# A change to a kernel

A Trainium2 kernel in Tile. Each change is traced through the code before it is run; then its result is given, and at the end why.

## The kernel

This version passes the check below. Parts that the changes do not touch are left out, as marked.

~~~python
from contextlib import ExitStack
import concourse.bass as bass
import concourse.tile as tile
from concourse import mybir
from concourse._compat import with_exitstack
from concourse.bass import ts
from concourse.masks import make_identity
F32 = mybir.dt.float32
AF = mybir.ActivationFunctionType
ALU = mybir.AluOpType
AX = mybir.AxisListType
PSUM = bass.MemoryType.PSUM
P = 128
B = 8
L = 512
E = 256
KC = E // P
TC = L // P
NS = 16
CG = P // NS
UNITS = E // CG
QR = 4
KCONV = 4
R = 64
FF = 4 * E
FC = FF // P
H = 16
DH = E // H
HP = 32
HG = P // HP
G = H // HG
EPS = 1e-5
_VECS = [
# ... lines 34 to 47 left out
_ROWS = ["ln1_g", "ln1_b", "ffn_b2"]
# ... lines 49 to 51 left out
def layernorm_stats(cx, x, name):
    nc = cx.nc
    st = cx.small.tile([P, TC, 6], F32, tag="st", name=f"st_{name}")
    mv = cx.small.tile([P, TC, 2], F32, tag="mv", name=f"mv_{name}")
    for c in range(TC):
        nc.vector.bn_stats(st[:, c, :], x[:, c, :])
    for c in range(TC):
        nc.vector.bn_aggr(mv[:, c, :], st[:, c, :])
    return mv, inv_sqrt(cx, mv[:, :, 1], 1.0, name)
def inv_sqrt(cx, v, scale, name):
    nc = cx.nc
    ve = cx.small.tile([P, TC], F32, tag="ve", name=f"ve_{name}")
    r = cx.small.tile([P, TC], F32, tag="rs", name=f"rs_{name}")
    nc.vector.tensor_scalar(ve, v, scale, EPS, ALU.mult, ALU.add)
    nc.gpsimd.tensor_tensor(r, ve, cx.neg_half[:, :TC], ALU.pow)
    return r
def normalize(cx, out, x, mv, r):
    for c in range(TC):
        cx.nc.vector.tensor_scalar(
            out[c], x[:, c, :], mv[:, c, 0:1], r[:, c : c + 1], ALU.subtract, ALU.mult
        )
def shift(cx, mv, r, name):
    nb = cx.small.tile([P, TC], F32, tag="nb", name=f"nb_{name}")
    cx.nc.vector.scalar_tensor_tensor(nb, mv[:, :, 0], -1.0, r, ALU.mult, ALU.mult)
    return nb
def normalize_act(cx, out, x, r, nb):
    for c in range(TC):
        cx.nc.scalar.activation(
            out[:, c, :], x[:, c, :], AF.Identity, bias=nb[:, c : c + 1], scale=r[:, c : c + 1]
        )
def to_channels(cx, src, k, tag, name, bufs=None):
    ps = cx.psum.tile([P, L], F32, tag=tag, name=name, bufs=bufs)
    for c in range(TC):
        cx.nc.tensor.transpose(ps[:, ts(c, P)], src[:, c, ts(k, P)], cx.ident)
    return ps
def load_a(cx, w):
# ... lines 88 to 90 left out
    a.in_proj = pool.tile([P, KC, 2 * E], F32, name="w_in")
    nc.sync.dma_start(a.in_proj, w["in_proj"].rearrange("(k p) m -> p k m", p=P))
    nc.sync.dma_start(cx.X[1], w["x"][1].rearrange("(c p) d -> p c d", p=P))
    a.x_proj = pool.tile([P, KC, R + 2 * NS], F32, name="w_x")
    nc.sync.dma_start(a.x_proj, w["x_proj"].rearrange("(k p) m -> p k m", p=P))
    a.dt_proj = pool.tile([R, E], F32, name="w_dt")
    nc.sync.dma_start(a.dt_proj, w["dt_proj"])
    a.out_proj = pool.tile([P, KC, E], F32, name="w_op")
    nc.sync.dma_start(a.out_proj, w["out_proj"].rearrange("(k p) m -> p k m", p=P))
    a.w1 = pool.tile([P, KC, FF], F32, name="w_1")
    nc.sync.dma_start(a.w1, w["w1"].rearrange("(k p) m -> p k m", p=P))
    a.w2 = pool.tile([P, FC, E], F32, name="w_2")
    nc.sync.dma_start(a.w2, w["w2"].rearrange("(k p) m -> p k m", p=P))
    for b in (2, 3, 4):
        nc.sync.dma_start(cx.X[b], w["x"][b].rearrange("(c p) d -> p c d", p=P))
    nc.gpsimd.dma_start(cx.gw, w["gates"].rearrange("g (k p) m -> p g k m", p=P))
    nc.vector.tensor_scalar_mul(cx.gw[:, 4:], cx.gw[:, 4:], 0.5)
    a.A = pool.tile([P, UNITS], F32, name="neg_a")
    nc.scalar.activation(a.A, cx.v["A_log"], AF.Exp)
    nc.vector.tensor_scalar_mul(a.A, a.A, -1.0)
    a.sum = pool.tile([P, QR, HP], F32, name="sum")
# ... lines 112 to 120 left out
def mamba_in(cx, a, t, b):
    nc, v = cx.nc, cx.v
    n = f"a{b}"
    def stats():
        t.x = cx.X[b]
        st = cx.small.tile([P, TC, 6], F32, tag="st", name=f"st_{n}")
        t.mv = cx.small.tile([P, TC, 2], F32, tag="mv_in", bufs=2, name=f"mv_{n}")
        for c in range(TC):
            nc.vector.bn_stats(st[:, c, :], t.x[:, c, :])
        for c in range(TC):
            nc.vector.bn_aggr(t.mv[:, c, :], st[:, c, :])
        ve = cx.small.tile([P, 2, TC], F32, tag="ve2", bufs=2, name=f"ve_{n}")
        t.r = cx.small.tile([P, 2, TC], F32, tag="rs2", bufs=2, name=f"rs_{n}")
        nc.vector.tensor_scalar(ve[:, 0, :], t.mv[:, :, 1], 1.0, EPS, ALU.mult, ALU.add)
        nc.vector.tensor_scalar(
            ve[:, 1, :], t.mv[:, :, 1], 1.0 + EPS, EPS * EPS, ALU.mult, ALU.add
        )
        nc.gpsimd.tensor_tensor(
            t.r.rearrange("p i c -> p (i c)"),
            ve.rearrange("p i c -> p (i c)"),
            cx.neg_half,
            ALU.pow,
        )
    def center():
        t.nb = cx.small.tile([P, TC], F32, tag="nb_u", bufs=2, name=f"nb_u_{n}")
        nc.vector.scalar_tensor_tensor(
            t.nb, t.mv[:, :, 0], -1.0, t.r[:, 0, :], ALU.mult, ALU.mult
        )
        nb = shift(cx, t.mv, t.r[:, 1, :], n)
        t.h = cx.tok.tile([P, TC, E], F32, tag="h", name=f"h_{n}")
        normalize_act(cx, t.h, t.x, t.r[:, 1, :], nb)
    def affine():
        nc.vector.tensor_mul(t.h, t.h, cx.rows3["ln1_g"])
        nc.vector.tensor_add(t.h, t.h, cx.rows3["ln1_b"])
    def square():
        t.ms = cx.small.tile([P, TC], F32, tag="ms", name=f"ms_{n}")
        sq = cx.ch.tile([P, E], F32, tag="sq", bufs=1, name=f"sq_{n}")
        for c in range(TC):
            nc.scalar.activation(sq, t.h[:, c, :], AF.Square, accum_out=t.ms[:, c : c + 1])
    def rms():
        t.rms = inv_sqrt(cx, t.ms, 1.0 / E, f"{n}_r")
    def residual():
        t.u = cx.tok.tile([P, TC, E], F32, tag="u", bufs=3, name=f"u_{n}")
        normalize_act(cx, t.u, t.x, t.r[:, 0, :], t.nb)
        nc.vector.tensor_add(t.u, t.u, t.h)
    def scale():
        for c in range(TC):
            nc.scalar.activation(
                t.h[:, c, :], t.h[:, c, :], AF.Copy, scale=t.rms[:, c : c + 1]
            )
        t.hT = cx.ch.tile([P, KC, L], F32, tag="T", bufs=3, name=f"hT_{n}")
        t.xi = cx.ch.tile([P, KC, KCONV - 1 + L], F32, tag="xi", bufs=1, name=f"xi_{n}")
        t.xc = cx.ch.tile([P, KC, L], F32, tag="xc", name=f"xc_{n}")
        t.zs = cx.ch.tile([P, KC, L], F32, tag="zs", name=f"zs_{n}")
        nc.gpsimd.memset(t.xi[:, :, 0 : KCONV - 1], 0.0)
    def turn(k):
        ps = to_channels(cx, t.h, k, "mm", f"ps_hT_{n}_{k}")
        nc.scalar.activation(t.hT[:, k, :], ps, AF.Copy, scale=v["rms_w"][:, k : k + 1])
    def proj(m):
        ps = cx.psum.tile([P, L], F32, tag="mm", name=f"ps_in_{n}_{m}")
# ... lines 181 to 195 left out
    def conv(k):
        for j in range(KCONV - 1):
            nc.vector.scalar_tensor_tensor(
                t.xc[:, k, :],
                t.xi[:, k, j : j + L],
                v["conv_w"][:, k * KCONV + j : k * KCONV + j + 1],
                t.xc[:, k, :],
                ALU.mult,
                ALU.add,
            )
    def silu_z():
        for k, ps in enumerate(t.z):
            nc.scalar.activation(t.zs[:, k, :], ps, AF.Silu)
    def silu_x():
        nc.scalar.activation(t.xc, t.xc, AF.Silu)
    def xproj():
        ps = cx.psum.tile([P, L], F32, tag="mm", name=f"ps_x_{n}")
# ... lines 213 to 220 left out
        t.dbc = cx.ch.tile([R + 2 * NS, L], F32, tag="dbc", bufs=1, name=f"dbc_{n}")
        nc.scalar.copy(t.dbc, ps[: R + 2 * NS, :])
        t.bc_d = cx.dram.tile([2 * NS, L], F32, tag="bc", name=f"bc_{n}")
        nc.sync.dma_start(t.bc_d, t.dbc[R : R + 2 * NS, :])
        t.dl = cx.ch.tile([P, KC, L], F32, tag="dl", bufs=1, name=f"dl_{n}")
        t.e = cx.tok.tile([P, KC, L], F32, tag="h", name=f"e_{n}")
    def dt(m):
        ps = cx.psum.tile([P, L], F32, tag="mm", name=f"ps_dt_{n}_{m}")
        nc.tensor.matmul(ps, a.dt_proj[:, ts(m, P)], t.dbc[:R, :], start=True, stop=True)
        bias = v["dt_b"][:, m : m + 1]
        nc.scalar.activation(t.dl[:, m, :], ps, AF.Relu, bias=bias)
        nc.scalar.activation(t.e[:, m, :], ps, AF.Abs, bias=bias)
    def rows():
        t.B = cx.bcast.tile([P, L], F32, tag="B", name=f"B_{n}")
        t.C = cx.bcast.tile([P, L], F32, tag="C", name=f"C_{n}")
        for i, to in enumerate((t.B, t.C)):
            nc.sync.dma_start(
                to, t.bc_d[i * NS : (i + 1) * NS, :].unsqueeze(0).to_broadcast([CG, NS, L])
            )
    def soft_exp():
        t.w = cx.tok.tile([P, KC, L], F32, tag="h", name=f"w_{n}")
        nc.scalar.activation(t.e, t.e, AF.Exp, scale=-1.0)
        nc.scalar.activation(t.w, t.e, AF.Identity, bias=cx.one)
    def soft_ln():
        t.ln = cx.ch.tile([P, KC, L], F32, tag="ln", bufs=1, name=f"ln_{n}")
        nc.scalar.activation(t.ln, t.w, AF.Ln)
    def soft():
        nc.vector.scalar_tensor_tensor(t.w, t.w, -1.0, t.e, ALU.add, ALU.subtract)
        nc.vector.tensor_add(t.dl, t.dl, t.ln)
        nc.vector.tensor_sub(t.dl, t.dl, t.w)
    def inputs():
        dx = cx.ch.tile([P, KC, L], F32, tag="dx", bufs=1, name=f"dx_{n}")
        nc.vector.tensor_mul(dx, t.dl, t.xc)
        for what, tile_ in (("dl", t.dl), ("dx", dx)):
            d = cx.dram.tile([KC, P, L], F32, tag=what, name=f"{what}_dram_{n}")
            nc.sync.dma_start(d.rearrange("k p l -> p k l"), tile_)
            setattr(t, what + "_d", d)
    pieces = {
        f.__name__: f
        for f in (
            stats, center, affine, square, rms, residual, scale, silu_z, silu_x, xproj, rows,
            soft_exp, soft_ln, soft, inputs,
        )
    }
    for name, f, count in (("turn", turn, KC), ("proj", proj, 2 * KC), ("conv", conv, KC), ("dt", dt, KC)):
# ... lines 266 to 268 left out
def unit_channels(u):
    return u // 16, u % 4, u // 4 % 4
def load_unit(cx, t, b, u, what):
    k, j, r = unit_channels(u)
    pair = getattr(t, what + "_rep")
    if u % 2 == 0:
        pair[u // 2] = cx.rep.tile(
            [P, 2, L], F32, tag=what, bufs=3 if what == "dl" else 2, name=f"{what}_rep_a{b}_{u}"
        )
    c0 = j * HP + r * CG
    src = getattr(t, what + "_d")[k, c0 : c0 + CG, :]
    cx.nc.sync.dma_start(
        pair[u // 2][:, u % 2, :], src.unsqueeze(1).to_broadcast([CG, NS, L])
    )
def decay(cx, a, t, b, u):
    t.da[u] = cx.psum.tile([P, L], F32, tag="da", bufs=3, name=f"da_a{b}_{u}")
    cx.nc.scalar.activation(
        t.da[u], t.dl_rep[u // 2][:, u % 2, :], AF.Exp, scale=a.A[:, u : u + 1]
    )
def increments(cx, t, b, pair):
    t.bx[pair] = cx.scan.tile([P, 2, L], F32, tag="bx", bufs=2, name=f"bx_a{b}_{pair}")
    cx.nc.gpsimd.tensor_mul(
        t.bx[pair], t.dx_rep[pair], t.B.unsqueeze(1).to_broadcast([P, 2, L])
    )
def scan_unit(cx, t, b, u):
    hs = cx.psum.tile([P, L], F32, tag="hs", bufs=1, name=f"hs_a{b}_{u}")
    cx.nc.vector.tensor_tensor_scan(hs, t.da[u], t.bx[u // 2][:, u % 2, :], 0.0, ALU.mult, ALU.add)
    t.hc[u] = cx.scan.tile([P, L], F32, tag="hc", bufs=5, name=f"hc_a{b}_{u}")
    cx.nc.vector.tensor_mul(t.hc[u], hs, t.C)
def sum_states(cx, a, t, b, quad):
    k, r = quad // QR, quad % QR
    if r == 0:
        t.y[k] = cx.psum.tile([P, L], F32, tag=f"y{k}", bufs=1, name=f"y_a{b}_{k}")
    for j in range(4):
        cx.nc.tensor.matmul(
            t.y[k][head(j), :],
            a.sum[:, r, :],
            t.hc[4 * quad + j],
            start=(r == 0),
            stop=(r == QR - 1),
        )
def mamba_out(cx, a, t, b):
    nc, v = cx.nc, cx.v
    n = f"o{b}"
    def gate_out(k):
        nc.vector.scalar_tensor_tensor(
            t.xc[:, k, :], t.xc[:, k, :], v["D"][:, k : k + 1], t.y[k], ALU.mult, ALU.add
        )
        nc.vector.tensor_mul(t.zs[:, k, :], t.zs[:, k, :], t.xc[:, k, :])
    def proj(i):
        c0 = 2 * i
        ps = cx.psum.tile([P, 2, E], F32, tag="mm", name=f"ps_op_{n}_{c0}")
# ... lines 321 to 329 left out
        nc.vector.tensor_add(t.u[:, c0 : c0 + 2, :], t.u[:, c0 : c0 + 2, :], ps)
    def bias():
        nc.gpsimd.tensor_add(t.x, t.x, cx.rows3["ffn_b2"])
    def residual():
        nc.gpsimd.tensor_add(t.x, t.x, t.u)
    def stats():
        t.mv2, t.r2 = layernorm_stats(cx, t.u, n)
    def norm():
        t.un = cx.tok.tile([P, TC, E], F32, tag="h", name=f"un_{n}")
        normalize_act(cx, t.un, t.u, t.r2, shift(cx, t.mv2, t.r2, n))
        t.h2 = cx.ch.tile([P, KC, L], F32, tag="T", bufs=3, name=f"h2_{n}")
    def turn(k):
        ps = to_channels(cx, t.un, k, "mm", f"ps_h2_{n}_{k}")
        nc.scalar.activation(
            t.h2[:, k, :],
            ps,
            AF.Identity,
            bias=v["b2"][:, k : k + 1],
            scale=v["g2"][:, k : k + 1],
        )
    def up(i):
        half, m0 = i // 4, i % 4 * 2
        if m0 == 0:
            t.f = cx.ch.tile([P, FC, L // 2], F32, tag="f", bufs=1, name=f"f_{n}_{half}")
        ps = cx.psum.tile([P, 2, L // 2], F32, tag="mm", name=f"ps_f_{n}_{i}")
# ... lines 355 to 370 left out
    def down(c):
        ps = cx.psum.tile([P, E], F32, tag="mm", name=f"ps_f2_{n}_{c}")
        for m in range(FC):
            nc.tensor.matmul(
                ps,
                t.f[:, m, ts(c % 2, P)],
                a.w2[:, m, :],
                start=(m == 0),
                stop=(m == FC - 1),
            )
        nc.vector.tensor_add(t.x[:, c, :], t.x[:, c, :], ps)
    pieces = {f.__name__: f for f in (bias, residual, stats, norm)}
    for name, f, count in (
        ("gate", gate_out, KC), ("proj", proj, 2), ("turn", turn, KC), ("up", up, 8), ("down", down, TC),
# ... lines 385 to 388 left out
GATES = (("f", 0.5), ("i", 0.5), ("g", 1.0))
WO = 3
def first_state(cx, name):
    s = cx.state.tile([P, KC, L], F32, tag="c", name=f"c_{name}_in")
    for k in range(KC):
        cx.nc.vector.tensor_copy(
            s[:, k, :], cx.twice_c[:, k : k + 1].to_broadcast([P, L])
        )
    return s
def gate(cx, n, g, m, xT, s, act, tag):
    nc = cx.nc
    ps = cx.psum.tile([P, L], F32, tag=tag, name=f"ps_{GATES[g][0]}{m}_{n}")
    for at, rhs in ((g, xT), (4 + g, s)):
# ... lines 402 to 410 left out
        act, ps, AF.Tanh, bias=cx.gate_b[:, g * KC + m : g * KC + m + 1], scale=GATES[g][1]
    )
def recurrent_step(cx, d, b, tok, tok_tag, ch, ch_tag):
# ... lines 414 to 416 left out
    def stats():
        t.x = cx.X[b]
        t.mv, t.r = layernorm_stats(cx, t.x, n)
    def norm():
        t.xn = tok.tile([P, TC, E], F32, tag=tok_tag, name=f"xn_{n}")
        normalize_act(cx, t.xn, t.x, t.r, shift(cx, t.mv, t.r, n))
    def turn(k):
        if k == 0:
            t.xT = ch.tile([P, KC, L], F32, tag=ch_tag[0], bufs=ch_tag[1], name=f"xT_{n}")
        ps = to_channels(cx, t.xn, k, cx.fill, f"ps_xT_{n}_{k}")
        nc.scalar.copy(t.xT[:, k, :], ps)
        if k == KC - 1 and d.keep:
            d.xT[b] = cx.xdram.tile([P, KC, L], F32, tag=f"xT{b}", name=f"xT_dram_{n}")
            nc.sync.dma_start(d.xT[b], t.xT)
    def product(g, m):
        if g == 0:
            t.act = [
                cx.tmp.tile([P, L], F32, tag=f"act_{what}", name=f"act_{what}{m}_{n}")
                for what, _ in GATES
            ]
        gate(cx, n, g, m, t.xT, d.s, t.act[g], cx.fill)
    def update(m):
        if m == 0:
            t.s = cx.state.tile([P, KC, L], F32, tag="c", name=f"c_{n}")
        f, i, g = t.act
        for what, by in ((f, d.s[:, m, :]), (i, g)):
            nc.vector.scalar_tensor_tensor(what, what, 1.0, by, ALU.add, ALU.mult)
        nc.vector.scalar_tensor_tensor(t.s[:, m, :], f, 0.5, i, ALU.mult, ALU.add)
        if m == KC - 1:
            d.s = t.s
    def output(i):
        if i == 0:
            t.pre = tok.tile([P, TC, E], F32, tag="pre", bufs=1, name=f"pre_{n}")
        ps = cx.psum.tile([P, 2, E], F32, tag=cx.fill, name=f"ps_o_{n}_{i}")
        for j in range(2):
            for k in range(KC):
                nc.tensor.matmul(
                    ps[:, j, :],
                    t.xT[:, k, ts(2 * i + j, P)],
                    cx.gw[:, WO, k, :],
                    start=(k == 0),
                    stop=(k == KC - 1),
                )
        nc.scalar.copy(t.pre[:, 2 * i : 2 * i + 2, :], ps)
        if i == 1:
            d.pre[b] = cx.xdram.tile([P, TC, E], F32, tag=f"pre{b}", name=f"pre_dram_{n}")
            nc.sync.dma_start(d.pre[b], t.pre)
    pieces = {f.__name__: f for f in (stats, norm)}
    for name, f, count in (("turn", turn, KC), ("update", update, KC), ("output", output, 2)):
# ... lines 466 to 471 left out
def state_output(cx, name, s, tag):
    nc = cx.nc
    cu = cx.out.tile([P, TC, E], F32, name=f"cu_{name}")
    for i in range(2):
        ps_c = cx.psum.tile([P, 2, E], F32, tag=tag, name=f"ps_cu_{name}_{i}")
# ... lines 477 to 491 left out
def step_output(cx, n, x, xT, cu):
    nc = cx.nc
    for c0 in range(0, TC, 2):
        ps_o = cx.psum.tile([P, 2, E], F32, tag="gate", name=f"ps_o_{n}_{c0}")
# ... lines 496 to 504 left out
        th = cx.out.tile([P, 2, E], F32, tag="th", bufs=2, name=f"th_{n}_{c0}")
# ... lines 506 to 508 left out
SLOTS = """
| o.gate1 q.g0 i.residual
| o.proj0 o.proj1 i.scale q.update0
| q.f1 i.turn0 i.turn1 o.stats o.bias
# ... lines 513 to 516 left out
| i.xproj o.down0
| i.dt0 i.dt1 o.down1 i.rows i.soft_exp
| c.gate0 o.up4 o.up5 o.up6 i.soft_ln
| o.up7 i.soft o.down2
| i.inputs q.g1 o.down3
| q.update1 q.output0 r.stats
| r.norm q.output1 e.stats
| r.turn0 r.turn1 e.center e.affine r.f0
| r.i0 e.square e.rms
""".strip().split("\n")
KEPT = (0, 4)
def mamba_and_recurrence(cx, a, w, d):
    nc = cx.nc
    T = [Ctx() for _ in range(B)]
    parts = {}
    for b, t in enumerate(T):
        t.da, t.hc, t.bx, t.dl_rep, t.dx_rep, t.y = {}, {}, {}, {}, {}, {}
# ... lines 534 to 536 left out
        for who, ahead, pieces in (
            ("e", 2, i), ("i", 1, i), ("c", 0, o), ("o", -1, o), ("r", -1, r), ("q", -2, r),
        ):
            parts[who, b - ahead] = pieces
    def run(b, names):
        for one in names.split():
            who, what = one.split(".")
            if (who, b) in parts:
                parts[who, b][what]()
    first = parts["i", -1]
    for what in (
        "stats center affine square rms residual scale turn0 turn1 proj0 proj1 conv0 conv1 "
        "proj2 proj3 silu_z silu_x xproj dt0 dt1 rows soft_exp soft_ln soft inputs"
    ).split():
        first[what]()
    for what, count in (("dl", 6), ("dx", 4)):
        for u in range(count):
            load_unit(cx, T[0], 0, u, what)
    run(-1, "e.stats e.center e.affine e.square e.rms")
# ... lines 556 to 558 left out
    for b in range(B + 2):
        t = T[b] if b < B else None
        after = T[b + 1] if b + 1 < B else None
        for slot, text in enumerate(SLOTS):
            early, late = text.split("|")
            if slot % 2 == 0 and (slot > 0 or b > 0):
                quad = slot // 2 - 1
                if quad >= 0:
                    if t:
                        sum_states(cx, a, t, b, quad)
                elif b <= B:
                    sum_states(cx, a, T[b - 1], b - 1, 7)
            if t:
# ... lines 572 to 576 left out
                for u in (2 * slot, 2 * slot + 1):
                    scan_unit(cx, t, b, u)
            run(b, early)
            late = late.split()
            for i in range(2):
# ... lines 582 to 586 left out
                half = len(late) // 2
                run(b, " ".join(late[half:] if i else late[:half]))
            if t:
                for what, ahead in (("dl", 6), ("dx", 4)):
                    for u in (2 * slot + ahead, 2 * slot + ahead + 1):
# ... lines 592 to 595 left out
            if slot == 14 and 2 <= b <= 4:
                old = b - 1
                cx.spilled[old] = cx.xdram.tile([P, TC, E], F32, tag=f"x{old}", name=f"x_dram_{old}")
                nc.sync.dma_start(cx.spilled[old], cx.X[old])
                cx.X[b + 3] = cx.X[old]
                nc.sync.dma_start(
                    cx.X[b + 3], w["x"][b + 3].rearrange("(c p) d -> p c d", p=P)
                )
def head(j):
    return slice(j * HP, (j + 1) * HP)
def load_attention(cx, w, pool):
    nc = cx.nc
    rows = pool.tile([P, len(_ROWS2), E], F32, name="rows2")
    nc.gpsimd.dma_start(rows, w["rows2"].partition_broadcast(P))
    for i, name in enumerate(_ROWS2):
        cx.rows[name] = rows[:, i, :]
        cx.rows3[name] = rows[:, i : i + 1, :].to_broadcast([P, TC, E])
    cx.uo = pool.tile([P, KC, E], F32, name="uo")
    nc.gpsimd.dma_start(cx.uo, w["uo"].rearrange("(k p) m -> p k m", p=P))
    nc.gpsimd.tensor_scalar_mul(cx.uo, cx.uo, 0.5)
    cx.watt = pool.tile([P, G, P], F32, name="watt")
    nc.gpsimd.dma_start(cx.watt, w["watt"].rearrange("g p m -> p g m"))
    cx.wv = pool.tile([P, G, E], F32, name="wv")
    nc.gpsimd.dma_start(cx.wv, w["wv"].rearrange("g p m -> p g m"))
    cx.ow = pool.tile([P, KC, E], F32, name="ow")
    nc.gpsimd.dma_start(cx.ow, w["ow"].rearrange("(k p) m -> p k m", p=P))
def fixed_tiles(cx):
# ... lines 623 to 625 left out
    for what in ("xp", "mp", "va0", "va1"):
        t = cx.fixed.tile([P, TC, H, HP], F32, name=what)
# ... lines 628 to 635 left out
def attention_in(cx, c, b):
# ... lines 637 to 641 left out
    def stats():
        t.mv, t.r = layernorm_stats(cx, x, n)
    def norm():
        for i in range(TC):
            nc.vector.tensor_scalar(
                xp[:, i, :, 0:DH],
                x[:, i, :].rearrange("p (h d) -> p h d", d=DH),
                t.mv[:, i, 0:1],
                t.r[:, i : i + 1],
                ALU.subtract,
                ALU.mult,
            )
        nc.gpsimd.tensor_add(x, x, cx.rows3["out_b"])
        t.xT = cx.att.tile([P, G, L], F32, tag="xT", name=f"xT_{n}")
        t.q = cx.att.tile([P, G, L], F32, tag="q", name=f"q_{n}")
        c.made[b] = t.xT, t.q
    def keys(g):
        ps = cx.psum.tile([P, L], F32, tag=cx.fill, name=f"ps_xT_{n}_{g}")
        for i in range(TC):
            nc.tensor.transpose(
                ps[:, ts(i, P)],
                xp[:, i, g * HG : (g + 1) * HG, :].rearrange("p h d -> p (h d)"),
                cx.ident,
            )
        nc.vector.tensor_copy(t.xT[:, g, :], ps)
    def queries(g):
        ps = cx.psum.tile([P, L], F32, tag=cx.fill, name=f"ps_q_{n}_{g}")
        nc.tensor.matmul(ps, cx.watt[:, g, :], t.xT[:, g, :], start=True, stop=True)
        nc.scalar.mul(t.q[:, g, :], ps, DH**-0.5)
    def vals(i):
        ps = cx.psum.tile([P, E], F32, tag=cx.fill, name=f"ps_v_{n}_{i}")
        for g in range(G):
            nc.tensor.matmul(
                ps, t.xT[:, g, ts(i, P)], cx.wv[:, g, :], start=(g == 0), stop=(g == G - 1)
            )
        nc.scalar.copy(va[:, i, :, 0:DH], ps.rearrange("p (h d) -> p h d", d=DH))
    pieces = {"stats": stats, "norm": norm}
# ... lines 679 to 684 left out
def scores(cx, name, lhs, rhs):
    pair = []
    for j0 in range(0, HG, 2):
        ps = cx.psum.tile([P, 2, L], F32, tag="two", bufs=3, name=f"{name}_{j0}")
        for i in range(2):
            rows = head(j0 + i)
            cx.nc.tensor.matmul(ps[:, i, :], lhs[rows, :], rhs[rows, :], start=True, stop=True)
        pair.append(ps)
    return pair
def row_max(cx, c, b, made, g, t):
    xT, q = made
    pair = scores(cx, f"ps_s_c{b}_{g}_{t}", q[:, g, ts(t, P)], xT[:, g, :])
    for i, ps in enumerate(pair):
        h = g * HG + 2 * i
        cx.nc.vector.tensor_reduce(
            c.mp[:, t, h : h + 2, DH], ps, AX.X, ALU.max, negate=True
        )
def take_max(cx, c, b, made, g):
    nc = cx.nc
    _, q = made
    ps = cx.psum.tile([P, L], F32, tag=cx.fill, name=f"ps_m_c{b}_{g}")
    for t in range(TC):
        nc.tensor.transpose(
            ps[:, ts(t, P)],
            c.mp[:, t, g * HG : (g + 1) * HG, :].rearrange("p h d -> p (h d)"),
            cx.ident,
        )
    nc.vector.tensor_add(q[:, g, :], q[:, g, :], ps)
def attend(cx, b, made, g, t):
    xT, q = made
    pair = scores(cx, f"ps_e_c{b}_{g}_{t}", xT[:, g, ts(t, P)], q[:, g, :])
    es = []
    for i, ps in enumerate(pair):
        e = cx.att.tile([P, 2, L], F32, tag="e", bufs=4, name=f"e_c{b}_{g}_{t}_{i}")
        cx.nc.scalar.activation(e, ps, AF.Exp)
        es.append(e)
    return es
def values(cx, c, b, g, t, es, po):
    for j in range(HG):
        cx.nc.tensor.matmul(
            po[head(j), :],
            c.va[b % 2][:, t, g * HG + j, :],
            es[j // 2][:, j % 2, :],
            start=(t == 0),
            stop=(t == TC - 1),
        )
def attention_out(cx, c, b):
# ... lines 732 to 735 left out
    def tokens(t):
        if t == 0:
            w.o = cx.att.tile([P, TC, E], F32, tag="o", bufs=1, name=f"o_{n}")
            w.o2 = cx.att.tile([P, KC, L], F32, tag="o2", bufs=1, name=f"o2_{n}")
        ps = cx.psum.tile([P, H, HP], F32, tag=cx.fill, name=f"ps_ot_{n}_{t}")
# ... lines 741 to 746 left out
        rs = cx.small.tile([P, H, 1], F32, tag="rsum", name=f"rsum_{n}_{t}")
# ... lines 748 to 752 left out
        )
    def turn(k):
        ps = to_channels(cx, w.o, k, cx.fill, f"ps_o2_{n}_{k}")
        nc.scalar.copy(w.o2[:, k, :], ps)
    def project(c0):
        ps = cx.psum.tile([P, 2, E], F32, tag=cx.fill, name=f"ps_w_{n}_{c0}")
        for i in range(2):
            for k in range(KC):
                nc.tensor.matmul(
                    ps[:, i, :],
                    w.o2[:, k, ts(c0 + i, P)],
                    cx.ow[:, k, :],
                    start=(k == 0),
                    stop=(k == KC - 1),
                )
        nc.vector.tensor_add(x[:, c0 : c0 + 2, :], x[:, c0 : c0 + 2, :], ps)
    pieces = {}
# ... lines 770 to 773 left out
    for c0 in range(0, TC, 2):
        pieces[f"project{c0 // 2}"] = lambda c0=c0: project(c0)
    return pieces
GAPS = """
# ... lines 778 to 782 left out
def late_output(cx, cu, d, b):
    nc = cx.nc
    t = Ctx()
    def load():
        t.pre = cx.att.tile([P, TC, E], F32, tag="pre", bufs=1, name=f"pre_back_{b}")
        nc.sync.dma_start(t.pre, d.pre[b])
    def add():
        nc.vector.tensor_add(t.pre, t.pre, cu)
        nc.scalar.activation(t.pre, t.pre, AF.Tanh)
        nc.vector.tensor_add(cx.X[b], cx.X[b], t.pre)
    return {"load": load, "add": add}
def attention(cx, c, d, d_b, cu):
    steps = [(b, g) for b in range(B) for g in range(G)]
    c.made, c.oT, behind = {}, {}, None
    late = [late_output(cx, cu, d_b, b) for b in range(B)]
    first = attention_in(cx, c, 0)
# ... lines 799 to 807 left out
    parts = {
        ("d", b): recurrent_step(cx, d, b, cx.att, "xn", cx.att, ("xnT", 2))
        for b in range(B)
    }
# ... lines 812 to 818 left out
    def fill(b, g, at):
        for one in GAPS[at].replace(":", " ").split():
            if one == "max":
                if (b, g) != steps[-1]:
                    b1, g1 = steps[steps.index((b, g)) + 1]
                    take_max(cx, c, b1, c.made[b1], g1)
                continue
            who, what = one.split(".")
            key = (who, b - 2 if who in "de" else b)
            if key in parts:
                parts[key][what]()
    def catch_up():
        b, g, t, es, po = behind
        values(cx, c, b, g, t, es, po)
        if t == TC - 1:
            cx.nc.vector.tensor_copy(c.oT[b][:, g, :], po)
    for at, (b, g) in enumerate(steps):
        if g == 0:
            c.oT[b] = cx.att.tile([P, G, L], F32, tag="oT", name=f"oT_c{b}")
        po = None
        for t in range(TC):
# ... lines 840 to 847 left out
            if po is None:
                po = cx.psum.tile([P, L], F32, tag="po", bufs=1, name=f"ps_o_c{b}_{g}")
# ... lines 850 to 852 left out
def stage_d_rest(cx, d, parts, out):
    for what in ("tokens0", "tokens1", "tokens2", "tokens3", "turn0", "turn1"):
        parts["o", B][what]()
    for what in ("project0", "project1"):
        parts["o", B][what]()
    for b in (B - 2, B - 1):
        for what in "stats norm turn0 turn1 f0 i0 g0 update0 f1 i1 g1 update1".split():
# ... lines 860 to 862 left out
    for b in range(B):
        xT = cx.keep.tile([P, KC, L], F32, tag="xTd", name=f"xT_back_{b}")
# ... lines 865 to 868 left out
def hybrid_kernel(ctx: ExitStack, tc: tile.TileContext, w, out):
    nc = tc.nc
    cx = Ctx()
    cx.nc = nc
    const = ctx.enter_context(tc.tile_pool(name="const", bufs=1))
    cx.small = ctx.enter_context(tc.tile_pool(name="small", bufs=4))
    cx.X = [const.tile([P, TC, E], F32, name=f"x{b}") for b in range(5)] + [None] * 3
    cx.spilled = {}
    cx.ident = const.tile([P, P], F32, name="ident")
    make_identity(nc, cx.ident)
    cx.one = const.tile([P, 1], F32, name="one")
    nc.gpsimd.memset(cx.one, 1.0)
    cx.neg_half = const.tile([P, 2 * TC], F32, name="neg_half")
    nc.gpsimd.memset(cx.neg_half, -0.5)
    nv = sum(c for _, c in _VECS)
    vecs = const.tile([P, nv], F32, name="vecs")
    nc.scalar.dma_start(vecs, w["vecs"])
    cx.v, at = {}, 0
    for name, cols in _VECS:
        cx.v[name] = vecs[:, at : at + cols]
        at += cols
    rows = const.tile([P, len(_ROWS), E], F32, name="rows")
    nc.scalar.dma_start(rows, w["rows"].partition_broadcast(P))
    cx.rows = {name: rows[:, i, :] for i, name in enumerate(_ROWS)}
    cx.rows3 = {
        name: rows[:, i : i + 1, :].to_broadcast([P, TC, E]) for i, name in enumerate(_ROWS)
    }
    cx.gw = const.tile([P, 7, KC, E], F32, name="gw")
    cx.gate_b = const.tile([P, 3 * KC], F32, name="gate_b")
    cx.twice_c = const.tile([P, KC], F32, name="twice_c")
    for g, (name, half) in enumerate((("bf", 0.5), ("bi", 0.5), ("bc", 1.0))):
        nc.vector.tensor_scalar_mul(cx.gate_b[:, g * KC : (g + 1) * KC], cx.v[name], half)
    nc.vector.tensor_scalar_mul(cx.twice_c, cx.v["in_c"], 2.0)
    def pool(stack, name, bufs, **kw):
        return stack.enter_context(tc.tile_pool(name=name, bufs=bufs, **kw))
# ... lines 904 to 910 left out
    cx.xdram = pool(ctx, "x_dram", 1, space=bass.MemoryType.DRAM)
    cx.state = pool(ctx, "state", 2)
    cx.tmp = pool(ctx, "tmp", 1)
    d_b = Ctx()
    d_b.name, d_b.keep, d_b.pre, d_b.xT = "b", False, {}, {}
    with ExitStack() as st:
        cx.wa = pool(st, "a_w", 1)
        cx.dram = pool(st, "a_dram", 2, space=bass.MemoryType.DRAM)
        cx.tok = pool(st, "a_tok", 2)
        cx.ch = pool(st, "a_ch", 2)
        cx.bcast = pool(st, "a_bcast", 2)
        cx.rep = pool(st, "a_rep", 2)
        cx.scan = pool(st, "a_scan", 2)
        cx.psum = pool(st, "a_psum", 2, space=PSUM)
        cx.fill = "mm"
# ... lines 926 to 931 left out
    for b, was in cx.spilled.items():
        cx.X[b] = back.tile([P, TC, E], F32, name=f"x_back{b}")
        nc.sync.dma_start(cx.X[b], was)
    d = Ctx()
    d.name, d.keep, d.xT, d.pre = "d", True, {}, {}
    with ExitStack() as st:
        cx.att = pool(st, "c_att", 2)
# ... lines 939 to 948 left out
        cx.keep = pool(st, "d_keep", 6)
        cx.out = pool(st, "d_out", 1)
        cx.psum = pool(st, "d_psum", 8, space=PSUM)
        cx.fill = "gate"
        stage_d_rest(cx, d, parts, out)
def lay_out(i):
    import numpy as np
    i = {k: np.asarray(v) for k, v in i.items()}
    A, F, T = "L0_attn_a_", "L0_ffn_", "L0_attn_b_"
    def cols(a):
        a = a.reshape(-1, P, *a.shape[1:])
        return np.moveaxis(a, 1, 0).reshape(P, -1)
# ... lines 961 to 1009 left out
def kernel(**inputs):
# ... lines 1011 to 1017 left out
    for name, a in lay_out(inputs).items():
        a = _np.ascontiguousarray(a)
        arrays[f"in_{name}_dram"] = a
        aps[name] = nc.dram_tensor(
            f"in_{name}_dram", a.shape, _mybir.dt.from_np(a.dtype), kind="ExternalInput"
        ).ap()
    out = nc.dram_tensor("out_0_dram", (B, L, E), F32, kind="ExternalOutput").ap()
# ... lines 1025 to 1029 left out
~~~

## The check

Each version is built for the chip and then run in the instruction-level simulator with its race detector on. The run must end, and the outputs must be finite and agree with the reference within bounds. A version can fail by a data race, a semaphore race, a deadlock, NaN or inf, wrong values, a read of memory that it has not written, or a refusal by the build. The simulator fills memory that was never written with NaN and refuses most reads of bytes that still belong to an earlier tile. Tile gives a tile its slot at its first write; tiles of one tag take their slots in the order in which the code first writes them, while other ready work may be reordered; a deadlock over slots is found when the kernel is built.

## Change 1, to the kernel above

~~~diff
--- before.py
+++ after.py
@@ -49,7 +49,7 @@
 _ROWS2 = ["bo", "out_b"]
 class Ctx:
     pass
-def layernorm_stats(cx, x, name):
+def token_stats(cx, x, name):
     nc = cx.nc
     st = cx.small.tile([P, TC, 6], F32, tag="st", name=f"st_{name}")
     mv = cx.small.tile([P, TC, 2], F32, tag="mv", name=f"mv_{name}")
@@ -57,24 +57,33 @@
         nc.vector.bn_stats(st[:, c, :], x[:, c, :])
     for c in range(TC):
         nc.vector.bn_aggr(mv[:, c, :], st[:, c, :])
-    return mv, inv_sqrt(cx, mv[:, :, 1], 1.0, name)
-def inv_sqrt(cx, v, scale, name):
-    nc = cx.nc
-    ve = cx.small.tile([P, TC], F32, tag="ve", name=f"ve_{name}")
-    r = cx.small.tile([P, TC], F32, tag="rs", name=f"rs_{name}")
-    nc.vector.tensor_scalar(ve, v, scale, EPS, ALU.mult, ALU.add)
-    nc.gpsimd.tensor_tensor(r, ve, cx.neg_half[:, :TC], ALU.pow)
+    return mv
+def inv_sqrt(cx, v, scales, name):
+    nc = cx.nc
+    n = len(scales)
+    ve = cx.small.tile([P, n, TC], F32, tag=f"ve{n}", name=f"ve_{name}")
+    r = cx.small.tile([P, n, TC], F32, tag=f"rs{n}", name=f"rs_{name}")
+    for i, (scale, eps) in enumerate(scales):
+        nc.vector.tensor_scalar(ve[:, i, :], v, scale, eps, ALU.mult, ALU.add)
+    nc.gpsimd.tensor_tensor(
+        r.rearrange("p n c -> p (n c)"),
+        ve.rearrange("p n c -> p (n c)"),
+        cx.neg_half[:, : n * TC],
+        ALU.pow,
+    )
     return r
-def normalize(cx, out, x, mv, r):
-    for c in range(TC):
-        cx.nc.vector.tensor_scalar(
-            out[c], x[:, c, :], mv[:, c, 0:1], r[:, c : c + 1], ALU.subtract, ALU.mult
-        )
-def shift(cx, mv, r, name):
-    nb = cx.small.tile([P, TC], F32, tag="nb", name=f"nb_{name}")
-    cx.nc.vector.scalar_tensor_tensor(nb, mv[:, :, 0], -1.0, r, ALU.mult, ALU.mult)
-    return nb
-def normalize_act(cx, out, x, r, nb):
+def layernorm_scales(cx, x, name, scales=((1.0, EPS),)):
+    nc = cx.nc
+    mv = token_stats(cx, x, name)
+    neg = cx.small.tile([P, TC], F32, tag="neg", name=f"neg_{name}")
+    nc.vector.tensor_scalar_mul(neg, mv[:, :, 0], -1.0)
+    r = inv_sqrt(cx, mv[:, :, 1], scales, name)
+    nb = cx.small.tile([P, len(scales), TC], F32, tag=f"nb{len(scales)}", name=f"nb_{name}")
+    for i in range(len(scales)):
+        nc.gpsimd.tensor_mul(nb[:, i, :], neg, r[:, i, :])
+    return [(r[:, i, :], nb[:, i, :]) for i in range(len(scales))]
+def normalize(cx, out, x, scales):
+    r, nb = scales
     for c in range(TC):
         cx.nc.scalar.activation(
             out[:, c, :], x[:, c, :], AF.Identity, bias=nb[:, c : c + 1], scale=r[:, c : c + 1]
@@ -104,7 +113,6 @@
     for b in (2, 3, 4):
         nc.sync.dma_start(cx.X[b], w["x"][b].rearrange("(c p) d -> p c d", p=P))
     nc.gpsimd.dma_start(cx.gw, w["gates"].rearrange("g (k p) m -> p g k m", p=P))
-    nc.vector.tensor_scalar_mul(cx.gw[:, 4:], cx.gw[:, 4:], 0.5)
     a.A = pool.tile([P, UNITS], F32, name="neg_a")
     nc.scalar.activation(a.A, cx.v["A_log"], AF.Exp)
     nc.vector.tensor_scalar_mul(a.A, a.A, -1.0)
@@ -123,32 +131,10 @@
     n = f"a{b}"
     def stats():
         t.x = cx.X[b]
-        st = cx.small.tile([P, TC, 6], F32, tag="st", name=f"st_{n}")
-        t.mv = cx.small.tile([P, TC, 2], F32, tag="mv_in", bufs=2, name=f"mv_{n}")
-        for c in range(TC):
-            nc.vector.bn_stats(st[:, c, :], t.x[:, c, :])
-        for c in range(TC):
-            nc.vector.bn_aggr(t.mv[:, c, :], st[:, c, :])
-        ve = cx.small.tile([P, 2, TC], F32, tag="ve2", bufs=2, name=f"ve_{n}")
-        t.r = cx.small.tile([P, 2, TC], F32, tag="rs2", bufs=2, name=f"rs_{n}")
-        nc.vector.tensor_scalar(ve[:, 0, :], t.mv[:, :, 1], 1.0, EPS, ALU.mult, ALU.add)
-        nc.vector.tensor_scalar(
-            ve[:, 1, :], t.mv[:, :, 1], 1.0 + EPS, EPS * EPS, ALU.mult, ALU.add
-        )
-        nc.gpsimd.tensor_tensor(
-            t.r.rearrange("p i c -> p (i c)"),
-            ve.rearrange("p i c -> p (i c)"),
-            cx.neg_half,
-            ALU.pow,
-        )
+        t.outer, t.inner = layernorm_scales(cx, t.x, n, ((1.0, EPS), (1.0 + EPS, EPS * EPS)))
     def center():
-        t.nb = cx.small.tile([P, TC], F32, tag="nb_u", bufs=2, name=f"nb_u_{n}")
-        nc.vector.scalar_tensor_tensor(
-            t.nb, t.mv[:, :, 0], -1.0, t.r[:, 0, :], ALU.mult, ALU.mult
-        )
-        nb = shift(cx, t.mv, t.r[:, 1, :], n)
-        t.h = cx.tok.tile([P, TC, E], F32, tag="h", name=f"h_{n}")
-        normalize_act(cx, t.h, t.x, t.r[:, 1, :], nb)
+        t.h = cx.tok.tile([P, TC, E], F32, tag="hh", bufs=1, name=f"h_{n}")
+        normalize(cx, t.h, t.x, t.inner)
     def affine():
         nc.vector.tensor_mul(t.h, t.h, cx.rows3["ln1_g"])
         nc.vector.tensor_add(t.h, t.h, cx.rows3["ln1_b"])
@@ -158,15 +144,16 @@
         for c in range(TC):
             nc.scalar.activation(sq, t.h[:, c, :], AF.Square, accum_out=t.ms[:, c : c + 1])
     def rms():
-        t.rms = inv_sqrt(cx, t.ms, 1.0 / E, f"{n}_r")
+        t.rms = inv_sqrt(cx, t.ms, ((1.0 / E, EPS),), f"{n}_r")
+    def outer():
+        t.u = cx.tok.tile([P, TC, E], F32, tag="u", bufs=3, name=f"u_{n}")
+        normalize(cx, t.u, t.x, t.outer)
     def residual():
-        t.u = cx.tok.tile([P, TC, E], F32, tag="u", bufs=3, name=f"u_{n}")
-        normalize_act(cx, t.u, t.x, t.r[:, 0, :], t.nb)
         nc.vector.tensor_add(t.u, t.u, t.h)
     def scale():
         for c in range(TC):
             nc.scalar.activation(
-                t.h[:, c, :], t.h[:, c, :], AF.Copy, scale=t.rms[:, c : c + 1]
+                t.h[:, c, :], t.h[:, c, :], AF.Copy, scale=t.rms[:, 0, c : c + 1]
             )
         t.hT = cx.ch.tile([P, KC, L], F32, tag="T", bufs=3, name=f"hT_{n}")
         t.xi = cx.ch.tile([P, KC, KCONV - 1 + L], F32, tag="xi", bufs=1, name=f"xi_{n}")
@@ -221,7 +208,7 @@
         t.dbc = cx.ch.tile([R + 2 * NS, L], F32, tag="dbc", bufs=1, name=f"dbc_{n}")
         nc.scalar.copy(t.dbc, ps[: R + 2 * NS, :])
         t.bc_d = cx.dram.tile([2 * NS, L], F32, tag="bc", name=f"bc_{n}")
-        nc.sync.dma_start(t.bc_d, t.dbc[R : R + 2 * NS, :])
+        nc.scalar.dma_start(t.bc_d, t.dbc[R : R + 2 * NS, :])
         t.dl = cx.ch.tile([P, KC, L], F32, tag="dl", bufs=1, name=f"dl_{n}")
         t.e = cx.tok.tile([P, KC, L], F32, tag="h", name=f"e_{n}")
     def dt(m):
@@ -241,27 +228,28 @@
         t.w = cx.tok.tile([P, KC, L], F32, tag="h", name=f"w_{n}")
         nc.scalar.activation(t.e, t.e, AF.Exp, scale=-1.0)
         nc.scalar.activation(t.w, t.e, AF.Identity, bias=cx.one)
+    def soft_rest():
+        nc.vector.scalar_tensor_tensor(t.e, t.w, -1.0, t.e, ALU.add, ALU.subtract)
+        nc.vector.tensor_sub(t.dl, t.dl, t.e)
     def soft_ln():
-        t.ln = cx.ch.tile([P, KC, L], F32, tag="ln", bufs=1, name=f"ln_{n}")
-        nc.scalar.activation(t.ln, t.w, AF.Ln)
+        nc.scalar.activation(t.w, t.w, AF.Ln)
     def soft():
-        nc.vector.scalar_tensor_tensor(t.w, t.w, -1.0, t.e, ALU.add, ALU.subtract)
-        nc.vector.tensor_add(t.dl, t.dl, t.ln)
-        nc.vector.tensor_sub(t.dl, t.dl, t.w)
-    def inputs():
-        dx = cx.ch.tile([P, KC, L], F32, tag="dx", bufs=1, name=f"dx_{n}")
-        nc.vector.tensor_mul(dx, t.dl, t.xc)
-        for what, tile_ in (("dl", t.dl), ("dx", dx)):
-            d = cx.dram.tile([KC, P, L], F32, tag=what, name=f"{what}_dram_{n}")
-            nc.sync.dma_start(d.rearrange("k p l -> p k l"), tile_)
-            setattr(t, what + "_d", d)
+        nc.vector.tensor_add(t.dl, t.dl, t.w)
+        t.dx = cx.ch.tile([P, KC, L], F32, tag="dx", bufs=1, name=f"dx_{n}")
+        nc.vector.tensor_mul(t.dx, t.dl, t.xc)
+    def store(what):
+        d = cx.dram.tile([KC, P, L], F32, tag=what, name=f"{what}_dram_{n}")
+        nc.sync.dma_start(d.rearrange("k p l -> p k l"), getattr(t, what))
+        setattr(t, what + "_d", d)
     pieces = {
         f.__name__: f
         for f in (
-            stats, center, affine, square, rms, residual, scale, silu_z, silu_x, xproj, rows,
-            soft_exp, soft_ln, soft, inputs,
+            stats, center, affine, square, rms, outer, residual, scale, silu_z, silu_x, xproj,
+            rows, soft_exp, soft_rest, soft_ln, soft,
         )
     }
+    for what in ("dl", "dx"):
+        pieces[f"store_{what}"] = lambda what=what: store(what)
     for name, f, count in (("turn", turn, KC), ("proj", proj, 2 * KC), ("conv", conv, KC), ("dt", dt, KC)):
         for i in range(count):
             pieces[f"{name}{i}"] = lambda f=f, i=i: f(i)
@@ -273,7 +261,7 @@
     pair = getattr(t, what + "_rep")
     if u % 2 == 0:
         pair[u // 2] = cx.rep.tile(
-            [P, 2, L], F32, tag=what, bufs=3 if what == "dl" else 2, name=f"{what}_rep_a{b}_{u}"
+            [P, 2, L], F32, tag=what, bufs=3, name=f"{what}_rep_a{b}_{u}"
         )
     c0 = j * HP + r * CG
     src = getattr(t, what + "_d")[k, c0 : c0 + CG, :]
@@ -290,15 +278,21 @@
     cx.nc.gpsimd.tensor_mul(
         t.bx[pair], t.dx_rep[pair], t.B.unsqueeze(1).to_broadcast([P, 2, L])
     )
-def scan_unit(cx, t, b, u):
-    hs = cx.psum.tile([P, L], F32, tag="hs", bufs=1, name=f"hs_a{b}_{u}")
-    cx.nc.vector.tensor_tensor_scan(hs, t.da[u], t.bx[u // 2][:, u % 2, :], 0.0, ALU.mult, ALU.add)
-    t.hc[u] = cx.scan.tile([P, L], F32, tag="hc", bufs=5, name=f"hc_a{b}_{u}")
-    cx.nc.vector.tensor_mul(t.hc[u], hs, t.C)
+def scan_pair(cx, t, b, pair):
+    units = (2 * pair, 2 * pair + 1)
+    hs = {}
+    for u in units:
+        hs[u] = cx.psum.tile([P, L], F32, tag="hs", name=f"hs_a{b}_{u}")
+        cx.nc.vector.tensor_tensor_scan(
+            hs[u], t.da[u], t.bx[pair][:, u % 2, :], 0.0, ALU.mult, ALU.add
+        )
+    for u in units:
+        t.hc[u] = cx.scan.tile([P, L], F32, tag="hc", bufs=6, name=f"hc_a{b}_{u}")
+        cx.nc.vector.tensor_mul(t.hc[u], hs[u], t.C)
 def sum_states(cx, a, t, b, quad):
     k, r = quad // QR, quad % QR
     if r == 0:
-        t.y[k] = cx.psum.tile([P, L], F32, tag=f"y{k}", bufs=1, name=f"y_a{b}_{k}")
+        t.y[k] = cx.psum.tile([P, L], F32, tag="y", bufs=1, name=f"y_a{b}_{k}")
     for j in range(4):
         cx.nc.tensor.matmul(
             t.y[k][head(j), :],
@@ -327,16 +321,19 @@
                     start=(k == 0),
                     stop=(k == KC - 1),
                 )
-        nc.vector.tensor_add(t.u[:, c0 : c0 + 2, :], t.u[:, c0 : c0 + 2, :], ps)
+        t.proj[c0] = ps
+    def add_proj():
+        for c0, ps in t.proj.items():
+            nc.vector.tensor_add(t.u[:, c0 : c0 + 2, :], t.u[:, c0 : c0 + 2, :], ps)
     def bias():
         nc.gpsimd.tensor_add(t.x, t.x, cx.rows3["ffn_b2"])
     def residual():
         nc.gpsimd.tensor_add(t.x, t.x, t.u)
     def stats():
-        t.mv2, t.r2 = layernorm_stats(cx, t.u, n)
+        t.scales = layernorm_scales(cx, t.u, n)
     def norm():
         t.un = cx.tok.tile([P, TC, E], F32, tag="h", name=f"un_{n}")
-        normalize_act(cx, t.un, t.u, t.r2, shift(cx, t.mv2, t.r2, n))
+        normalize(cx, t.un, t.u, t.scales[0])
         t.h2 = cx.ch.tile([P, KC, L], F32, tag="T", bufs=3, name=f"h2_{n}")
     def turn(k):
         ps = to_channels(cx, t.un, k, "mm", f"ps_h2_{n}_{k}")
@@ -378,10 +375,14 @@
                 start=(m == 0),
                 stop=(m == FC - 1),
             )
-        nc.vector.tensor_add(t.x[:, c, :], t.x[:, c, :], ps)
-    pieces = {f.__name__: f for f in (bias, residual, stats, norm)}
+        t.down[c] = ps
+    def add(c):
+        nc.vector.tensor_add(t.x[:, c, :], t.x[:, c, :], t.down[c])
+    t.proj, t.down = {}, {}
+    pieces = {f.__name__: f for f in (add_proj, bias, residual, stats, norm)}
     for name, f, count in (
-        ("gate", gate_out, KC), ("proj", proj, 2), ("turn", turn, KC), ("up", up, 8), ("down", down, TC),
+        ("gate", gate_out, KC), ("proj", proj, 2), ("turn", turn, KC), ("up", up, 8),
+        ("down", down, TC), ("add", add, TC),
     ):
         for i in range(count):
             pieces[f"{name}{i}"] = lambda f=f, i=i: f(i)
@@ -416,10 +417,10 @@
     t = Ctx()
     def stats():
         t.x = cx.X[b]
-        t.mv, t.r = layernorm_stats(cx, t.x, n)
+        t.scales = layernorm_scales(cx, t.x, n)
     def norm():
         t.xn = tok.tile([P, TC, E], F32, tag=tok_tag, name=f"xn_{n}")
-        normalize_act(cx, t.xn, t.x, t.r, shift(cx, t.mv, t.r, n))
+        normalize(cx, t.xn, t.x, t.scales[0])
     def turn(k):
         if k == 0:
             t.xT = ch.tile([P, KC, L], F32, tag=ch_tag[0], bufs=ch_tag[1], name=f"xT_{n}")
@@ -446,7 +447,7 @@
             d.s = t.s
     def output(i):
         if i == 0:
-            t.pre = tok.tile([P, TC, E], F32, tag="pre", bufs=1, name=f"pre_{n}")
+            t.pre = tok.tile([P, TC, E], F32, tag=tok_tag, name=f"pre_{n}")
         ps = cx.psum.tile([P, 2, E], F32, tag=cx.fill, name=f"ps_o_{n}_{i}")
         for j in range(2):
             for k in range(KC):
@@ -460,7 +461,7 @@
         nc.scalar.copy(t.pre[:, 2 * i : 2 * i + 2, :], ps)
         if i == 1:
             d.pre[b] = cx.xdram.tile([P, TC, E], F32, tag=f"pre{b}", name=f"pre_dram_{n}")
-            nc.sync.dma_start(d.pre[b], t.pre)
+            nc.scalar.dma_start(d.pre[b], t.pre)
     pieces = {f.__name__: f for f in (stats, norm)}
     for name, f, count in (("turn", turn, KC), ("update", update, KC), ("output", output, 2)):
         for i in range(count):
@@ -507,24 +508,56 @@
         nc.scalar.activation(th, th, AF.Tanh)
         nc.vector.tensor_add(x[:, c0 : c0 + 2, :], x[:, c0 : c0 + 2, :], th)
 SLOTS = """
-| o.gate1 q.g0 i.residual
-| o.proj0 o.proj1 i.scale q.update0
-| q.f1 i.turn0 i.turn1 o.stats o.bias
+| o.gate1 q.g0 i.residual i.rms
+| o.proj0 i.scale o.proj1 q.update0
+o.add_proj | q.f1 i.turn0 i.turn1 o.stats o.bias
 | i.proj0 o.norm i.proj1 o.residual
 | o.turn0 o.turn1 i.conv0 q.i1
 | o.up0 i.conv1 o.up1 i.proj2 i.proj3 i.silu_z
 i.silu_x | o.up2 o.up3
-| i.xproj o.down0
-| i.dt0 i.dt1 o.down1 i.rows i.soft_exp
-| c.gate0 o.up4 o.up5 o.up6 i.soft_ln
-| o.up7 i.soft o.down2
-| i.inputs q.g1 o.down3
-| q.update1 q.output0 r.stats
-| r.norm q.output1 e.stats
-| r.turn0 r.turn1 e.center e.affine r.f0
-| r.i0 e.square e.rms
+| i.xproj o.down0 e.stats
+o.add0 | i.dt0 i.dt1 o.down1 e.center i.soft_exp
+o.add1 | c.gate0 o.up4 o.up5 o.up6 i.rows i.soft_rest i.soft_ln
+| o.up7 i.soft o.down2 e.affine
+o.add2 | q.g1 o.down3 e.outer
+o.add3 | q.update1 q.output0 r.stats i.store_dl
+| r.norm q.output1 i.store_dx
+| r.turn0 r.turn1 r.f0
+| r.i0 e.square
 """.strip().split("\n")
-KEPT = (0, 4)
+LAST = """
+| o.gate1 q.g0
+| o.proj0 o.proj1 q.update0
+o.add_proj | q.f1 o.stats o.bias
+| o.norm q.i1 o.residual
+| o.turn0 o.turn1 o.up0 o.up1
+| o.up2 o.up3 o.down0
+o.add0 | o.down1 q.g1
+o.add1 | o.up4 q.update1 q.output0 o.up5
+| o.up6 o.up7 q.output1
+| c.gate0 o.down2 o.down3
+o.add2 o.add3 | r.stats
+| r.norm
+| r.turn0 r.turn1 r.f0 r.i0
+| r.g0 r.update0
+| r.f1 r.i1
+| r.g1 r.update1 r.output0 r.output1
+""".strip().split("\n")
+REST = """
+| o.gate1
+| o.proj0 o.proj1
+o.add_proj | o.stats o.bias
+| o.norm o.residual o.turn0 o.turn1
+| o.up0 o.up1 o.up2 o.up3 o.down0
+o.add0 | o.down1
+o.add1 | o.up4 o.up5 o.up6 o.up7
+| o.down2
+o.add2 | o.down3
+o.add3 | r.stats r.norm r.turn0 r.turn1
+| r.f0 r.i0 r.g0 r.update0
+| r.f1 r.i1 r.g1 r.update1
+| r.output0 r.output1
+""".strip().split("\n")
 def mamba_and_recurrence(cx, a, w, d):
     nc = cx.nc
     T = [Ctx() for _ in range(B)]
@@ -543,63 +576,67 @@
             who, what = one.split(".")
             if (who, b) in parts:
                 parts[who, b][what]()
-    first = parts["i", -1]
-    for what in (
-        "stats center affine square rms residual scale turn0 turn1 proj0 proj1 conv0 conv1 "
-        "proj2 proj3 silu_z silu_x xproj dt0 dt1 rows soft_exp soft_ln soft inputs"
-    ).split():
-        first[what]()
-    for what, count in (("dl", 6), ("dx", 4)):
-        for u in range(count):
+    run(
+        -1,
+        "i.stats e.stats i.center i.affine i.square i.outer i.rms i.residual i.scale i.turn0 i.turn1 "
+        "i.proj0 i.proj1 i.conv0 i.conv1 e.center e.outer i.proj2 i.proj3 i.silu_z i.silu_x i.xproj "
+        "e.affine i.dt0 i.dt1 i.rows i.soft_exp i.soft_rest i.soft_ln i.soft i.store_dl i.store_dx "
+        "e.square",
+    )
+    for u in range(6):
+        for what in ("dl", "dx"):
             load_unit(cx, T[0], 0, u, what)
-    run(-1, "e.stats e.center e.affine e.square e.rms")
     increments(cx, T[0], 0, 0)
     for u in range(3):
         decay(cx, a, T[0], 0, u)
-    for b in range(B + 2):
+    for b in range(B + 1):
         t = T[b] if b < B else None
         after = T[b + 1] if b + 1 < B else None
-        for slot, text in enumerate(SLOTS):
+        for slot, text in enumerate(REST if b == B else LAST if b == B - 1 else SLOTS):
             early, late = text.split("|")
-            if slot % 2 == 0 and (slot > 0 or b > 0):
-                quad = slot // 2 - 1
-                if quad >= 0:
-                    if t:
-                        sum_states(cx, a, t, b, quad)
-                elif b <= B:
+            late = late.split()
+            def sums():
+                if slot % 2 == 0 and t and slot > 0:
+                    sum_states(cx, a, t, b, slot // 2 - 1)
+                elif slot == 0 and b > 0:
                     sum_states(cx, a, T[b - 1], b - 1, 7)
+            if slot in (0, 8):
+                sums()
+            run(b, early)
             if t:
                 pair = slot + 1
                 if pair < 16:
                     increments(cx, t, b, pair)
                 elif after:
                     increments(cx, after, b + 1, 0)
-                for u in (2 * slot, 2 * slot + 1):
-                    scan_unit(cx, t, b, u)
-            run(b, early)
-            late = late.split()
+                scan_pair(cx, t, b, slot)
             for i in range(2):
                 u = 2 * slot + 3 + i
                 if t and u < UNITS:
                     decay(cx, a, t, b, u)
                 elif t and after:
                     decay(cx, a, after, b + 1, u - UNITS)
-                half = len(late) // 2
+                half = (len(late) + 1) // 2
                 run(b, " ".join(late[half:] if i else late[:half]))
+                if i == 0 and slot not in (0, 8):
+                    sums()
             if t:
-                for what, ahead in (("dl", 6), ("dx", 4)):
-                    for u in (2 * slot + ahead, 2 * slot + ahead + 1):
+                for what in ("dl", "dx"):
+                    for u in (2 * slot + 6, 2 * slot + 7):
                         if u < UNITS:
                             load_unit(cx, t, b, u, what)
                         elif after:
                             load_unit(cx, after, b + 1, u - UNITS, what)
-            if slot == 14 and 2 <= b <= 4:
+            if b == 0 and slot == 4:
+                nc.vector.tensor_scalar_mul(cx.gw[:, 4:], cx.gw[:, 4:], 0.5)
+            if slot == 15 and 2 <= b <= 4:
                 old = b - 1
                 cx.spilled[old] = cx.xdram.tile([P, TC, E], F32, tag=f"x{old}", name=f"x_dram_{old}")
                 nc.sync.dma_start(cx.spilled[old], cx.X[old])
-                cx.X[b + 3] = cx.X[old]
+            if slot == 2 and 3 <= b <= 5:
+                cx.X[b + 2] = cx.X[b - 2]
                 nc.sync.dma_start(
-                    cx.X[b + 3], w["x"][b + 3].rearrange("(c p) d -> p c d", p=P)
+                    cx.X[b + 2], w["x"][b + 2].rearrange("(c p) d -> p c d", p=P)
                 )
 def head(j):
     return slice(j * HP, (j + 1) * HP)
@@ -640,14 +677,15 @@
     xp, va = c.xp, c.va[b % 2]
     t = Ctx()
     def stats():
-        t.mv, t.r = layernorm_stats(cx, x, n)
+        t.mv = token_stats(cx, x, n)
+        t.r = inv_sqrt(cx, t.mv[:, :, 1], ((1.0, EPS),), n)
     def norm():
         for i in range(TC):
             nc.vector.tensor_scalar(
                 xp[:, i, :, 0:DH],
                 x[:, i, :].rearrange("p (h d) -> p h d", d=DH),
                 t.mv[:, i, 0:1],
-                t.r[:, i : i + 1],
+                t.r[:, 0, i : i + 1],
                 ALU.subtract,
                 ALU.mult,
             )
~~~

### Trace

1. Hunks in order.
 - `layernorm_stats` is split into `token_stats`, `inv_sqrt` (tags `ve1/ve2`, `rs1/rs2`, shape [P,n,TC]) and `layernorm_scales` (tags `neg`, `nb1/nb2`, with a gpsimd multiply).
 - The scaling of `cx.gw[:, 4:]` leaves `load_a`.
 - `mamba_in`: `t.h` goes to tag `hh` bufs=1, `outer` is separate, `ln` is gone, and there are new pieces `soft_rest`, `store_dl`, `store_dx`.
 - `bc_d` and `pre` stores move to the scalar queue.
 - `dx` rep bufs 2→3, `hc` 5→6, `hs` 1→pool default 2, `y0`/`y1` merged into `y`.
 - `proj` and `down` leave PSUM tiles in `t.proj`/`t.down` for `add_proj`/`add`.
 - Recurrent `pre` goes to `tok_tag`.
 - `SLOTS` is rewritten, `LAST` and `REST` are new, and the loop runs B+1 trips.
 - Spill and reload of `X` are separated.
 - Attention uses `t.r[:, 0, ...]`.

2. PSUM banks. Stage A was mm 2 + da 3 + hs 1 + y0 1 + y1 1 = 8. It is now mm 2 + da 3 + hs 2 + y 1 = 8. Each tile is [P,512] F32 or smaller, so one bank each. It fits.

3. Does the shared `y` slot lose y[0]? Quads 0–3 are summed at slots 2, 4, 6 and 8. `c.gate0` reads `t.y[0]` at slot 9 in both `SLOTS` and `LAST`. Quad 4 first writes y[1] at slot 10. Quad 7 comes at slot 0 of the next trip, before `o.gate1` reads it there; the next y[0] starts at slot 2. For b=8, `elif slot == 0 and b > 0` still sums T[7]. Every reader precedes the next first write, so there is neither a cycle nor a stale read.

4. `hc` with six slots. At slot 2, hc 0–3 await quad 0 and `scan_pair` writes 4 and 5, which makes six; `sums()` follows in the same slot, and slot 3 reuses 0 and 1. At slots 8 and 0 the sums come first. At slot 15 pair 15 holds 30 and 31 alongside 28 and 29. Six suffices.

5. `hs` and `da`. `scan_pair(s)` writes two `hs` tiles, then reads both before the next pair. Before it, da 2s, 2s+1 and 2s+2 are live; the scan releases two and the slot decays 2s+3 and 2s+4. The prelude decays units 0–2. Three banks are exactly enough. Each vector instruction has one PSUM input (`t.da[u]`, then `hs[u]`), within the Trainium skill's PSUM rule.

6. Can the held `mm` tiles deadlock with two slots?
 - `SLOTS` slot 1: `proj0 i.scale proj1 q.update0` takes both slots. Neither scale nor update takes PSUM, and `o.add_proj` opens slot 2.
 - down0 (slot 7) is followed by add0 at the start of slot 8; down1 by add1 at 9; down2 by add2 at 11; down3 by add3 at 12. At most a piece without PSUM stands between.
 - `LAST`: down1 then `q.g1` in slot 6 needs two. down2 and down3 in slot 9 take both, and slot 10 opens with `o.add2 o.add3`.
 - `REST` holds one at a time.

 No mm first write waits on a later release.

7. `f` has one slot: up0–up3, down0, down1, then up4. All three lists keep that order.

8. `tok` tags. `hh`: `e.center` at slot 8 follows the earlier element's `i.turn1` at slot 2; in the prelude `e.center` also follows `i.turn1`. `u`, bufs=3: `e.outer` at slot 11 creates u[b+2], while u[b-1] ended at slot 3. For `h`, the printed users are un (slots 3–4), e (8–9) and w (8–10). The tag passed to `recurrent_step` in stage A is left out; if it is `h`, pre (12–13) and xn (13–14) add at most two live tiles. The caller for stage D passes "xn" from a pool of two; the order in `GAPS` is left out.

9. Softplus. `soft_rest` computes e = (w−1)−e and dl −= e; then `soft_ln` makes w = ln w, and `soft` adds it to dl and forms dx. This is the old sum in another order. `soft_exp` is at slot 8; `soft_rest` and `soft_ln` follow at 9, `soft` at 10. The in-place accesses have exactly matching elements.

10. Are `dl_d`/`dx_d` set before `load_unit`? `store_dl` is at slot 12 and `store_dx` at slot 13. The loads of the next element begin at the end of slot 13 (2·13+6 = 32). The store is traced first and Tile orders the DRAM read behind it. Rep tags: loading pair s+3 at slot s leaves s+2 and s+3 live, within three slots; the prelude fills pairs 0–2.

11. `rows` moves to slot 9, after `xproj` stores `bc_d`. `increments` needs B at slot 15. B and C have two slots each, one per live element.

12. Statistics. `e.square` at slot 15 writes `t.ms`; `i.rms` at slot 0 of the next trip reads it, and `i.scale` at slot 1 reads `t.rms[:, 0, c:c+1]`. The prelude runs `e.square` for element 1, and its own `i.square` before `i.rms`. `neg_half[:, :n*TC]` gives 4 or 8 columns, all set to −0.5. Bias is −mean·r, as before. The gpsimd multiplies touch SBUF only.

13. `gw` scaling now happens at b=0, slot 4. The first printed gate with a state is `r.f0` of element 0 at b=1, slot 14. It is scaled once, before use.

14. X reuse. X[1] finishes at `o.add3`, b=2 slot 12; `r.norm` reads it at 13; the spill is at 15. X[5] takes that tile at b=3 slot 2, and `e.stats` reads it at slot 7. The last is X[7] at b=5 slot 2, after the spill of X[3] at b=4 slot 15. Same tile, so the write waits for the spill read.

15. Loop end. Element 5 finishes its q pieces in `LAST`. Element 6 runs every r piece in `LAST`, element 7 in `REST`; `q` is absent at b=8, so nothing repeats. `r.stats` follows add3 in both lists. `act_*` tiles are rewritten only after the preceding update. `LAST` has 16 lines, as 32 units need.

16. SBUF, from printed tiles in bytes: const about 38816, small about 1792, state 8192, tmp 6144, a_w 24960, tok 24576, ch 52256, bcast 8192, rep 24576, scan 20480. The sum is about 209984. The Trainium skill's SBUF page gives about 208 KiB usable, 212992. Growth is about 2.3 KiB (`hc` +2048, `small` about +256; `ln` −4096 offsets `dx` +4096). About 3 KB remains; the pools in lines left out cannot be counted.

17. Queues. Moving `bc_d` and `pre` to scalar keeps the HWDGE path; Tile waits on each completion. `KEPT` has no other printed use.

18. Weighing. No certain fault appears. The riskiest access is the single `y` bank shared by both halves, closed by `c.gate0` at slot 9 before quad 4 at slot 10. The thin SBUF margin remains the main doubt. A pass is forecast.

Verdict before the run: it passes the check (chance of passing: 85 in 100).

### Result

The version passed the check. It also gave the right result on a Trainium2 chip.

## Why change 1 passed

A near version deadlocked:

~~~text
DeadlockException: Deadlock detected!
Tile h_a1_194 (needed by I-195, InstActivation from kernel.py::88) is waiting for a slot of tag 'hh' of pool 'a_tok' (bufs=1); all of that tag's slots are held by h_a0_189.
If the tiles on a line above must be live at the same time, raise bufs= for their tag or give some of them another tag.
  line 1063, in kernel: with _tile.TileContext(nc) as tc:
~~~

From that version to this one:

~~~diff
--- before.py
+++ after.py
@@ -579,8 +579,8 @@
     run(
         -1,
-        "i.stats e.stats i.center e.center i.affine i.square i.outer i.rms i.residual i.scale "
-        "e.affine e.outer i.turn0 i.turn1 i.proj0 i.proj1 i.conv0 i.conv1 i.proj2 i.proj3 "
-        "i.silu_z i.silu_x i.xproj i.dt0 i.dt1 i.rows i.soft_exp i.soft_rest i.soft_ln i.soft "
-        "i.store_dl i.store_dx e.square",
+        "i.stats e.stats i.center i.affine i.square i.outer i.rms i.residual i.scale i.turn0 i.turn1 "
+        "i.proj0 i.proj1 i.conv0 i.conv1 e.center e.outer i.proj2 i.proj3 i.silu_z i.silu_x i.xproj "
+        "e.affine i.dt0 i.dt1 i.rows i.soft_exp i.soft_rest i.soft_ln i.soft i.store_dl i.store_dx "
+        "e.square",
     )
     for u in range(6):
~~~

The riskiest line is `tag="hh", bufs=1`: every element's normalised tile now shares one slot. Element 0's `t.h` is read by `i.residual`, rewritten in place by `i.scale`, and last read by `i.turn0` and `i.turn1`. Element 1's `t.h` is first written by `e.center`.

The deciding rule starts from the check text and the message: tiles of one tag are first written in code order, and a slot must be released before the next tile takes it; under `tc.manual_schedule`, as here, each listed engine also keeps the written order, so a write that waits for a slot holds up everything written after it on its engine.

The passing prelude writes `i.scale i.turn0 i.turn1` and only later `e.center`. `SLOTS` keeps the same order: `i.turn1` stands in slot 2 and the next `e.center` in slot 8. Each slot is free before its next first write.

The near version ran `i.center e.center i.affine`. Its message names h_a1 waiting for tag 'hh', held by h_a0. The pieces that release h_a0, up to `i.turn1`, stood after `e.center`, and `tc.manual_schedule`, in lines left out, holds each engine to the written order, so the build stopped. Between the two versions the prelude string differs; `e.center`, `e.outer` and `e.affine` move behind the turns.

Before change 1, `t.h` used tag `h` in a pool of two, and the prelude ran `e.center` after every `i` piece of element 0.

The trace in hindsight. The forecast was right. Step 8 decided it: "in the prelude `e.center` also follows `i.turn1`", the order that the near version breaks.

Step 6 is false twice. "REST holds one at a time": its slot 1 runs `o.proj0 o.proj1`, holding both `mm` slots until `o.add_proj`. "At most a piece without PSUM stands between": after `o.down1` in `SLOTS` come two, `e.center` and `i.soft_exp`, before `o.add1`. Neither takes an `mm` slot, so the conclusion holds.

Step 8's stage A `tok_tag`, the stage D order, and step 16's width of `vecs` and remaining pools rested on left-out lines. The pass settles that the build found space and no slot cycle; the correct chip run is separate evidence.

To carry over. When a change moves a tile to a tag with `bufs=1` and interleaves two elements where `tc.manual_schedule` fixes the engines' order, check in every sequence, the prelude included, that the first element's last reader is written before the second element's first write.
